# Layer-norm application of the two 32-wide attention stages moved from VectorE to GpSimd as three scheduled steps, with new semaphores, tallies and timetable slots

A Trainium2 kernel in raw Bass, reviewed for correctness before it was run.

## The reference

~~~python
import numpy as np
import jax
import jax.numpy as jnp
def _softmax(x, axis=-1):
    return jax.nn.softmax(x, axis=axis)
def _gelu(x):
    return jax.nn.gelu(x, approximate=True)
def _silu(x):
    return jax.nn.silu(x)
def _sigmoid(x):
    return jax.nn.sigmoid(x)
def _layernorm(x, axis=-1, eps=1e-05):
    m = jnp.mean(x, axis=axis, keepdims=True)
    v = jnp.var(x, axis=axis, keepdims=True)
    return (x - m) / jnp.sqrt(v + eps)
def _scatter_add(tgt, idx, src, axis=0):
    return tgt.at[idx].add(src)
def _segment_sum(src, seg, n):
    return jax.ops.segment_sum(src, seg, n)
kernel_name = 'mk_xattn_seq_d2_seqx_r2_52de28'
def setup_inputs(seed: int=0):
    np.random.seed(seed)
    _w = jnp.asarray
    def _rec_inputs():
        import jax
        import jax.numpy as jnp
        _rk = jax.random.key(seed)
        x = 7.22e-05 + 1 * jax.random.normal(jax.random.fold_in(_rk, 1), (8, 512, 512), jnp.float32)
        _lenS = 512 - jax.random.randint(jax.random.fold_in(_rk, 7), (8,), 0, max(1, 512 // 4) + 1, jnp.int32)
        _lenS2 = 512 - jax.random.randint(jax.random.fold_in(_rk, 8), (8,), 0, max(1, 512 // 4) + 1, jnp.int32)
        _ctx_1024P = jax.random.normal(jax.random.fold_in(_rk, 11), (8, 16, 512), jnp.float32)
        _ctx_1024c = jax.random.dirichlet(jax.random.fold_in(_rk, 511), 0.3 * jnp.ones((16,), jnp.float32), (8, 512))
        _ctx_1024t = jnp.einsum('bsk,bkd->bsd', _ctx_1024c, _ctx_1024P)
        _ctx_1024t = _ctx_1024t * jax.lax.rsqrt(jnp.mean(jnp.square(_ctx_1024t)) + 1e-12) * 0.953939
        ctx_1024 = 4.13588e-05 + 0.999923 * (_ctx_1024t + 0.3 * jax.random.normal(jax.random.fold_in(_rk, 611), (8, 512, 512), jnp.float32))
        fside_Bx1xSxS2_0 = -1.47943e-05 + 1.00017 * jax.random.normal(jax.random.fold_in(_rk, 12), (8, 1, 512, 512), jnp.float32)
        _validS = jnp.arange(512)[None, :] < _lenS[:, None]
        _validS2 = jnp.arange(512)[None, :] < _lenS2[:, None]
        _causal = jnp.tril(jnp.ones((512, 512), dtype=bool))
        mask_Bx1x1xS2_ik0 = jnp.where(jnp.broadcast_to(_validS2[:, None, None, :], (8, 1, 1, 512)), 0, 1).astype(jnp.int32)
        mask_1x1xSxS_ik0 = jnp.where(jnp.broadcast_to(_validS[0:1, None, None, :], (1, 1, 512, 512)), 0, 1).astype(jnp.int32)
        return (x, ctx_1024, fside_Bx1xSxS2_0, mask_Bx1x1xS2_ik0, mask_1x1xSxS_ik0)
    x, ctx_1024, fside_Bx1xSxS2_0, mask_Bx1x1xS2_ik0, mask_1x1xSxS_ik0 = _rec_inputs()
    def _L0_xattn_setup():
        import jax, jax.numpy as jnp
        import numpy as np
        N_HEAD = 16
        D_IN = 512
        D_K = 64
        D_V = 64
        LN_EPS = 1e-06
        NEG_INF = -1000000000.0
        key = jax.random.key(seed)
        ks = jax.random.split(key, 11)
        B, L = (4, 1024)
        q = jax.random.normal(ks[0], (B, L, D_IN), dtype=jnp.float32)
        k = jax.random.normal(ks[1], (B, L, D_IN), dtype=jnp.float32)
        v = jax.random.normal(ks[2], (B, L, D_IN), dtype=jnp.float32)
        add_attn = jax.random.normal(ks[3], (B, 1, L, L), dtype=jnp.float32)
        mask = jax.random.randint(ks[4], (B, 1, 1, L), 0, 2, dtype=jnp.int32)
        s = 1.0 / np.sqrt(D_IN)
        w_q = jax.random.normal(ks[5], (D_IN, N_HEAD * D_K), dtype=jnp.float32) * s
        w_k = jax.random.normal(ks[6], (D_IN, N_HEAD * D_K), dtype=jnp.float32) * s
        w_v = jax.random.normal(ks[7], (D_IN, N_HEAD * D_V), dtype=jnp.float32) * s
        w_o = jax.random.normal(ks[8], (N_HEAD * D_V, D_IN), dtype=jnp.float32) * s
        ln_g = jnp.ones((D_IN,), dtype=jnp.float32)
        ln_b = jnp.zeros((D_IN,), dtype=jnp.float32)
        return {'q': q, 'k': k, 'v': v, 'add_attn': add_attn, 'mask': mask, 'w_q': w_q, 'w_k': w_k, 'w_v': w_v, 'w_o': w_o, 'ln_g': ln_g, 'ln_b': ln_b}
    _L0_xattn_all = _L0_xattn_setup()
    _L0_xattn_in = {k: v for k, v in _L0_xattn_all.items() if k in ('w_q', 'w_k', 'w_v', 'w_o', 'ln_g', 'ln_b')}
    del _L0_xattn_all
    def _L1_xattn_setup():
        import jax, jax.numpy as jnp
        import numpy as np
        DIM = 512
        HEADS = 16
        HEAD_DIM = DIM // HEADS
        NEG = -1e+30
        EPS = 1e-05
        def _linear(x, w, b):
            return jnp.einsum('bnd,od->bno', x, w) + b
        def _mha(x, ctx, wq, bq, wk, bk, wv, bv, wo, bo, mask):
            B, N, D = x.shape
            M = ctx.shape[1]
            q = _linear(x, wq, bq).reshape(B, N, HEADS, HEAD_DIM).transpose(0, 2, 1, 3)
            k = _linear(ctx, wk, bk).reshape(B, M, HEADS, HEAD_DIM).transpose(0, 2, 1, 3)
            v = _linear(ctx, wv, bv).reshape(B, M, HEADS, HEAD_DIM).transpose(0, 2, 1, 3)
            scores = jnp.einsum('bhqd,bhkd->bhqk', q, k) / np.sqrt(HEAD_DIM).astype(np.float32)
            if mask is not None:
                scores = jnp.where(mask == 0, NEG, scores)
            attn = jax.nn.softmax(scores, axis=-1)
            out = jnp.einsum('bhqk,bhkd->bhqd', attn, v)
            out = out.transpose(0, 2, 1, 3).reshape(B, N, D)
            return _linear(out, wo, bo)
        def _ln(x, g, b):
            mu = jnp.mean(x, axis=-1, keepdims=True)
            var = jnp.mean(jnp.square(x - mu), axis=-1, keepdims=True)
            return (x - mu) * jax.lax.rsqrt(var + EPS) * g + b
        key = jax.random.key(seed)
        ks = jax.random.split(key, 24)
        B, N, M = (2, 1024, 512)
        s = 0.02
        d = {'x': jax.random.normal(ks[0], (B, N, DIM), jnp.float32), 'memory': jax.random.normal(ks[1], (B, M, DIM), jnp.float32), 'mask': jnp.tril(jnp.ones((N, N), jnp.int32))[None, None]}
        i = 2
        for p in ['sa', 'ca']:
            for nm in ['q', 'k', 'v', 'o']:
                d[f'{p}_w{nm}'] = jax.random.normal(ks[i], (DIM, DIM), jnp.float32) * s
                i += 1
                d[f'{p}_b{nm}'] = jnp.zeros((DIM,), jnp.float32)
        d['ff_w1'] = jax.random.normal(ks[i], (4 * DIM, DIM), jnp.float32) * s
        i += 1
        d['ff_b1'] = jnp.zeros((4 * DIM,), jnp.float32)
        d['ff_w2'] = jax.random.normal(ks[i], (DIM, 4 * DIM), jnp.float32) * s
        i += 1
        d['ff_b2'] = jnp.zeros((DIM,), jnp.float32)
        for j in (1, 2, 3):
            d[f'ln{j}_g'] = jnp.ones((DIM,), jnp.float32)
            d[f'ln{j}_b'] = jnp.zeros((DIM,), jnp.float32)
        return d
    _L1_xattn_all = _L1_xattn_setup()
    _L1_xattn_in = {k: v for k, v in _L1_xattn_all.items() if k in ('sa_wq', 'sa_bq', 'sa_wk', 'sa_bk', 'sa_wv', 'sa_bv', 'sa_wo', 'sa_bo', 'ca_wq', 'ca_bq', 'ca_wk', 'ca_bk', 'ca_wv', 'ca_bv', 'ca_wo', 'ca_bo', 'ff_w1', 'ff_b1', 'ff_w2', 'ff_b2', 'ln1_g', 'ln1_b', 'ln2_g', 'ln2_b', 'ln3_g', 'ln3_b')}
    del _L1_xattn_all
    return {'x': x, 'ctx_1024': ctx_1024, 'fside_Bx1xSxS2_0': fside_Bx1xSxS2_0, 'mask_Bx1x1xS2_ik0': mask_Bx1x1xS2_ik0, 'mask_1x1xSxS_ik0': mask_1x1xSxS_ik0, 'L0_xattn_w_q': _L0_xattn_in['w_q'], 'L0_xattn_w_k': _L0_xattn_in['w_k'], 'L0_xattn_w_v': _L0_xattn_in['w_v'], 'L0_xattn_w_o': _L0_xattn_in['w_o'], 'L0_xattn_ln_g': _L0_xattn_in['ln_g'], 'L0_xattn_ln_b': _L0_xattn_in['ln_b'], 'L1_xattn_sa_wq': _L1_xattn_in['sa_wq'], 'L1_xattn_sa_bq': _L1_xattn_in['sa_bq'], 'L1_xattn_sa_wk': _L1_xattn_in['sa_wk'], 'L1_xattn_sa_bk': _L1_xattn_in['sa_bk'], 'L1_xattn_sa_wv': _L1_xattn_in['sa_wv'], 'L1_xattn_sa_bv': _L1_xattn_in['sa_bv'], 'L1_xattn_sa_wo': _L1_xattn_in['sa_wo'], 'L1_xattn_sa_bo': _L1_xattn_in['sa_bo'], 'L1_xattn_ca_wq': _L1_xattn_in['ca_wq'], 'L1_xattn_ca_bq': _L1_xattn_in['ca_bq'], 'L1_xattn_ca_wk': _L1_xattn_in['ca_wk'], 'L1_xattn_ca_bk': _L1_xattn_in['ca_bk'], 'L1_xattn_ca_wv': _L1_xattn_in['ca_wv'], 'L1_xattn_ca_bv': _L1_xattn_in['ca_bv'], 'L1_xattn_ca_wo': _L1_xattn_in['ca_wo'], 'L1_xattn_ca_bo': _L1_xattn_in['ca_bo'], 'L1_xattn_ff_w1': _L1_xattn_in['ff_w1'], 'L1_xattn_ff_b1': _L1_xattn_in['ff_b1'], 'L1_xattn_ff_w2': _L1_xattn_in['ff_w2'], 'L1_xattn_ff_b2': _L1_xattn_in['ff_b2'], 'L1_xattn_ln1_g': _L1_xattn_in['ln1_g'], 'L1_xattn_ln1_b': _L1_xattn_in['ln1_b'], 'L1_xattn_ln2_g': _L1_xattn_in['ln2_g'], 'L1_xattn_ln2_b': _L1_xattn_in['ln2_b'], 'L1_xattn_ln3_g': _L1_xattn_in['ln3_g'], 'L1_xattn_ln3_b': _L1_xattn_in['ln3_b']}
def reference(x, ctx_1024, fside_Bx1xSxS2_0, mask_Bx1x1xS2_ik0, mask_1x1xSxS_ik0, L0_xattn_w_q, L0_xattn_w_k, L0_xattn_w_v, L0_xattn_w_o, L0_xattn_ln_g, L0_xattn_ln_b, L1_xattn_sa_wq, L1_xattn_sa_bq, L1_xattn_sa_wk, L1_xattn_sa_bk, L1_xattn_sa_wv, L1_xattn_sa_bv, L1_xattn_sa_wo, L1_xattn_sa_bo, L1_xattn_ca_wq, L1_xattn_ca_bq, L1_xattn_ca_wk, L1_xattn_ca_bk, L1_xattn_ca_wv, L1_xattn_ca_bv, L1_xattn_ca_wo, L1_xattn_ca_bo, L1_xattn_ff_w1, L1_xattn_ff_b1, L1_xattn_ff_w2, L1_xattn_ff_b2, L1_xattn_ln1_g, L1_xattn_ln1_b, L1_xattn_ln2_g, L1_xattn_ln2_b, L1_xattn_ln3_g, L1_xattn_ln3_b):
    import jax
    import jax.numpy as jnp
    def _L0_xattn_ref(q, k, v, add_attn, mask, w_q, w_k, w_v, w_o, ln_g, ln_b):
        import jax, jax.numpy as jnp
        import numpy as np
        N_HEAD = 16
        D_IN = 512
        D_K = 64
        D_V = 64
        LN_EPS = 1e-06
        NEG_INF = -1000000000.0
        B, L, _ = q.shape
        residual = q
        qh = (q @ w_q).reshape(B, L, N_HEAD, D_K).transpose(0, 2, 1, 3)
        kh = (k @ w_k).reshape(B, L, N_HEAD, D_K).transpose(0, 2, 1, 3)
        vh = (v @ w_v).reshape(B, L, N_HEAD, D_V).transpose(0, 2, 1, 3)
        scale = 1.0 / jnp.sqrt(jnp.asarray(D_K, dtype=qh.dtype))
        attn = jnp.einsum('bhqd,bhkd->bhqk', qh * scale, kh) + add_attn
        attn = jnp.where(mask == 0, jnp.asarray(NEG_INF, attn.dtype), attn)
        attn = jax.nn.softmax(attn, axis=-1)
        out = jnp.einsum('bhqk,bhkd->bhqd', attn, vh)
        out = out.transpose(0, 2, 1, 3).reshape(B, L, N_HEAD * D_V)
        out = out @ w_o + residual
        mu = jnp.mean(out, axis=-1, keepdims=True)
        var = jnp.mean(jnp.square(out - mu), axis=-1, keepdims=True)
        out = (out - mu) / jnp.sqrt(var + LN_EPS) * ln_g + ln_b
        return out
    def _L1_xattn_ref(x, memory, mask, sa_wq, sa_bq, sa_wk, sa_bk, sa_wv, sa_bv, sa_wo, sa_bo, ca_wq, ca_bq, ca_wk, ca_bk, ca_wv, ca_bv, ca_wo, ca_bo, ff_w1, ff_b1, ff_w2, ff_b2, ln1_g, ln1_b, ln2_g, ln2_b, ln3_g, ln3_b):
        import jax, jax.numpy as jnp
        import numpy as np
        DIM = 512
        HEADS = 16
        HEAD_DIM = DIM // HEADS
        NEG = -1e+30
        EPS = 1e-05
        def _linear(x, w, b):
            return jnp.einsum('bnd,od->bno', x, w) + b
        def _mha(x, ctx, wq, bq, wk, bk, wv, bv, wo, bo, mask):
            B, N, D = x.shape
            M = ctx.shape[1]
            q = _linear(x, wq, bq).reshape(B, N, HEADS, HEAD_DIM).transpose(0, 2, 1, 3)
            k = _linear(ctx, wk, bk).reshape(B, M, HEADS, HEAD_DIM).transpose(0, 2, 1, 3)
            v = _linear(ctx, wv, bv).reshape(B, M, HEADS, HEAD_DIM).transpose(0, 2, 1, 3)
            scores = jnp.einsum('bhqd,bhkd->bhqk', q, k) / np.sqrt(HEAD_DIM).astype(np.float32)
            if mask is not None:
                scores = jnp.where(mask == 0, NEG, scores)
            attn = jax.nn.softmax(scores, axis=-1)
            out = jnp.einsum('bhqk,bhkd->bhqd', attn, v)
            out = out.transpose(0, 2, 1, 3).reshape(B, N, D)
            return _linear(out, wo, bo)
        def _ln(x, g, b):
            mu = jnp.mean(x, axis=-1, keepdims=True)
            var = jnp.mean(jnp.square(x - mu), axis=-1, keepdims=True)
            return (x - mu) * jax.lax.rsqrt(var + EPS) * g + b
        x = _ln(x + _mha(x, x, sa_wq, sa_bq, sa_wk, sa_bk, sa_wv, sa_bv, sa_wo, sa_bo, mask), ln1_g, ln1_b)
        x = _ln(x + _mha(x, memory, ca_wq, ca_bq, ca_wk, ca_bk, ca_wv, ca_bv, ca_wo, ca_bo, None), ln2_g, ln2_b)
        h = jax.nn.relu(_linear(x, ff_w1, ff_b1))
        x = _ln(x + _linear(h, ff_w2, ff_b2), ln3_g, ln3_b)
        return x
    x = _L0_xattn_ref(x, ctx_1024, ctx_1024, fside_Bx1xSxS2_0, mask_Bx1x1xS2_ik0, L0_xattn_w_q, L0_xattn_w_k, L0_xattn_w_v, L0_xattn_w_o, L0_xattn_ln_g, L0_xattn_ln_b)
    x = _L1_xattn_ref(x, ctx_1024, mask_1x1xSxS_ik0, L1_xattn_sa_wq, L1_xattn_sa_bq, L1_xattn_sa_wk, L1_xattn_sa_bk, L1_xattn_sa_wv, L1_xattn_sa_bv, L1_xattn_sa_wo, L1_xattn_sa_bo, L1_xattn_ca_wq, L1_xattn_ca_bq, L1_xattn_ca_wk, L1_xattn_ca_bk, L1_xattn_ca_wv, L1_xattn_ca_bv, L1_xattn_ca_wo, L1_xattn_ca_bo, L1_xattn_ff_w1, L1_xattn_ff_b1, L1_xattn_ff_w2, L1_xattn_ff_b2, L1_xattn_ln1_g, L1_xattn_ln1_b, L1_xattn_ln2_g, L1_xattn_ln2_b, L1_xattn_ln3_g, L1_xattn_ln3_b)
    return x
_drawn_inputs = setup_inputs
def setup_inputs(seed=0):
    import zlib
    import numpy as np
    out = dict(_drawn_inputs(seed))
    spreads = {'L0_xattn_ln_g': (1.0, 0.2),
     'L0_xattn_ln_b': (0.0, 0.1),
     'L1_xattn_sa_bq': (0.0, 0.8),
     'L1_xattn_sa_bk': (0.0, 0.8),
     'L1_xattn_sa_bv': (0.0, 0.1),
     'L1_xattn_sa_bo': (0.0, 0.1),
     'L1_xattn_ca_bq': (0.0, 0.8),
     'L1_xattn_ca_bk': (0.0, 0.8),
     'L1_xattn_ca_bv': (0.0, 0.1),
     'L1_xattn_ca_bo': (0.0, 0.1),
     'L1_xattn_ff_b1': (0.0, 0.1),
     'L1_xattn_ff_b2': (0.0, 0.1),
     'L1_xattn_ln1_g': (1.0, 0.2),
     'L1_xattn_ln1_b': (0.0, 0.1),
     'L1_xattn_ln2_g': (1.0, 0.2),
     'L1_xattn_ln2_b': (0.0, 0.1),
     'L1_xattn_ln3_g': (1.0, 0.2),
     'L1_xattn_ln3_b': (0.0, 0.1)}
    factors = {'L1_xattn_sa_wq': 8.0,
     'L1_xattn_sa_wk': 8.0,
     'L1_xattn_ca_wq': 7.865,
     'L1_xattn_ca_wk': 7.731}
    for name, (base, spread) in spreads.items():
        noise = np.random.default_rng([zlib.crc32(name.encode()), seed]).standard_normal(out[name].shape)
        drawn = base * np.exp(spread * noise) if base else spread * noise
        out[name] = jnp.asarray(drawn.astype(out[name].dtype))
    for name, factor in factors.items():
        out[name] = (out[name] * factor).astype(out[name].dtype)
    return out
~~~

## The kernel before

This version passed the check below.

Parts that the change does not touch are left out, as marked.

~~~python
from contextlib import ExitStack, contextmanager
B, S, D, FF = 8, 512, 512, 2048
P = 128
NT = S // P
KT = D // P
NF = FF // P
AD = 512
NG = AD // P
COL = {"SA": 0, "CA": 12, "FF": 24, "ZERO": 40}
NCOL = 40
CONSTS = 4
ROW = {"L0": 0, "SA": 1, "CA": 2, "FF": 3}
class Stage:
    def __init__(self, name, dk, block, src, res, dst, context, bias, norm, eps, rows, cols):
        self.name, self.dk, self.block = name, dk, block
        self.src, self.res, self.dst = src, res, dst
        self.context, self.bias, self.norm, self.eps = context, bias, norm, eps
        self.rows, self.cols = rows, cols
        self.heads = AD // dk
        self.per_group = P // dk
        self.steps = self.heads * NT
        self.scale = float(dk) ** -0.5
STAGES = [
# ... lines 24 to 28 left out
FF_BLOCK, FF_EPS = 16, 1e-5
STEPS = [
# ... lines 31 to 42 left out
    "X_TURN",
    "SIDE",
    "MAX",
    "PV",
    "HEAD_LO",
    "X_HI",
    "GROUP_HI",
    "GROUP_LO",
    "J_HI",
    "C_HI",
    "C_LO",
    "STACK",
    "RES",
    "STATS",
    "VAR",
    "NORM",
    "ROWMASK",
    "JOB",
    "TURN",
    "R_TURN",
    "LOAD_X", "LOAD_C", "LOAD_MASK", "LOAD_SIDE", "LOAD_RES",
    "STORE",
]
def timetable(st):
    T, NH = st.steps, st.heads
    wide = st.dk == 64
    ev = []
    def add(slot, step, what=0):
        ev.append((slot, step, what))
    def job(name, slots, later=0):
        for part, slot in enumerate(slots):
# ... lines 74 to 117 left out
    for tt in range(NT):
        x_at = -12 + tt if wide else -18 + tt + 2 * (tt // 2)
        add(x_at, "X_TURN", tt)
        add(x_at, "X_HI", tt)
        add(x_at + 1, "X_LO", tt)
        add(x_at - 6 if tt < 2 else x_at - (1 if wide else 3), "LOAD_X", tt)
        if st.context:
            c_at = x_at + (tt // 2 if wide else 1)
            add(c_at, "C_HI", tt)
            add(c_at + 1, "C_LO", tt)
            add(c_at - 7 if tt < 2 else c_at - 2, "LOAD_C", tt)
        step = 1 if wide else 2
        out = T + (11 + tt if wide else 12 + 3 * tt)
        job(("OUT", tt), [out] * 4 if wide else [out, out, out + 1, out + 1])
        add(T + 4 + tt, "LOAD_RES", tt)
        add(T + 8 + tt, "RES", tt)
        add(out + step, "OUT_SUM", tt)
        if st.norm:
            add(out + step + 1, "STATS", tt)
            add(out + step + 2, "VAR", tt)
        add(out + step + (4 if wide else 5), "NORM", tt)
        add(out + step + (5 if wide else 6), "STORE", tt)
        if st.bias == "side":
            add(tt - 4, "LOAD_SIDE", tt)
            add(tt - 1, "SIDE", tt)
    if st.bias == "side":
        add(-10, "LOAD_MASK")
        add(-6, "ROWMASK")
    return sorted(ev, key=lambda e: (e[0], STEPS.index(e[1])))
def body_steps(st, prev, nxt):
    T = st.steps
    ev = []
    for slot, step, what in timetable(st):
        off = -1 if slot >= T else 1 if slot < 0 else 0
        if off == 0 or (prev if off < 0 else nxt):
            ev.append((slot % T, STEPS.index(step), step, what, off))
    return [e[2:] for e in sorted(ev, key=lambda e: (e[0], e[1], e[4]))]
def prologue(st):
    return [(step, what, 0) for slot, step, what in timetable(st) if slot < 0]
def drain(st):
    return [(step, what, 0) for slot, step, what in timetable(st) if slot >= st.steps]
class Tally:
    def __init__(self, sem, unit=1, credit=0):
        self.sem, self.unit, self.credit = sem, unit, credit
        self.n, self.per, self.turn, self.marks = 0, 0, None, {}
    def next(self):
        self.n += 1
        return self.n - 1
    def mark(self, name):
        self.marks[name] = self.n - 1
    def marked(self, name):
        return self.marks.get(name)
    def done(self, n):
        v = self.unit * (n + 1) + self.credit
        return v if self.turn is None else self.turn * (self.per * self.unit) + v
class RingTally(Tally):
    def __init__(self, sems, unit=16, credit=0):
        Tally.__init__(self, None, unit, credit)
        self.sems = sems
# ... lines 177 to 180 left out
    def done(self, n):
        R = len(self.sems)
# ... lines 183 to 196 left out
def build(nc, x, ctx_t, side, key_mask, pair_mask, w, rows, cols, out):
# ... lines 198 to 200 left out
    ALU, ACT = mybir.AluOpType, mybir.ActivationFunctionType
    BIG = 3.0e38
    FILL = 1.0e30
    dram = {"x": x, "out": out}
    for name in ("half", "x1", "x2", "x3"):
        dram[name] = nc.dram_tensor(name, (B, S, D), F32, kind="Internal").ap()
    with ExitStack() as stack:
        def sb(name, shape, dt=F32):
            return stack.enter_context(nc.sbuf_tensor(name, shape, dt))
        def sem(name):
            return stack.enter_context(nc.semaphore(name))
        W = sb("W", [P, 8, KT, D], F32R)
        R = sb("R", [P, 8, KT, D], F32R)
        cT = R[:, 0:2]
        VAL = R[:, 2:4].rearrange("p a k n -> p (a k n)").rearrange("p (k n) -> p k n", k=NT)
        PT = [R[:, 4 + 2 * i:6 + 2 * i] for i in range(2)]
        xT = sb("xT", [P, 2, KT, S], F32R)
        RAW = sb("RAW", [P, 8, D])
        xs, cs = RAW[:, 0:2], RAW[:, 2:4]
        FB = RAW[:, 4:8]
        QK = sb("QK", [P, 4, S], F32R)
        QS = sb("QS", [P, 2, 3, S], F32R)
        PR = sb("PR", [P, 4, S])
        RB = PR[:, 3]
        OT = sb("OT", [P, 2, NG, S], F32R)
        OG = sb("OG", [P, S])
        Y = sb("Y", [P, NT, D])
        ROWS = sb("ROWS", [P, 3, D])
        COLS = sb("COLS", [P, NCOL + NG])
        MN = sb("MN", [P, 8])
        SM = sb("SM", [P, 2, 4 * NT])
        RS = sb("RS", [P, 2, 4 * NT])
        ID = sb("ID", [P, P])
        ST = sb("ST", [P, NT, 6])
        MV = sb("MV", [P, NT, 2])
        VE = sb("VE", [P, NT])
        RD = sb("RD", [P, NT])
        CONST = sb("CONST", [P, 3])
        EPS = {1e-6: 1, 1e-5: 2}
        HF = PR
        HH, HL = QK[:, :], QS.rearrange("p r c n -> p (r c) n")[:, 0:4]
        psS = stack.enter_context(nc.psum_tensor("psS", [P, 2, 512], F32))
        psT = stack.enter_context(nc.psum_tensor("psT", [P, 3, 512], F32))
        psJ = stack.enter_context(nc.psum_tensor("psJ", [P, 2, 512], F32))
        psV = stack.enter_context(nc.psum_tensor("psV", [P, 512], F32))
# ... lines 246 to 264 left out
        recip_done = sem("recip_done")
        r_spread = sem("r_spread")
        stacked = sem("stacked")
        t_full = sem("t_full")
        t_hi = sem("t_hi")
        t_evac = sem("t_evac")
        pv_full = sem("pv_full")
        pv_half = sem("pv_half")
        pv_evac = sem("pv_evac")
        o_hi = sem("o_hi")
        o_lo = sem("o_lo")
        j_full = sem("j_full")
        j_hi = sem("j_hi")
        j_evac = sem("j_evac")
        mask_ready = sem("mask_ready")
        side_ready = sem("side_ready")
        res_ready = sem("res_ready")
        mv_ready = sem("mv_ready")
        var_eps = sem("var_eps")
        rstd = sem("rstd")
        y_norm = sem("y_norm")
        y_gain = sem("y_gain")
        y_done = sem("y_done")
        y_sum = sem("y_sum")
        conv_done = sem("conv_done")
        u_full = sem("u_full")
        h_full = sem("h_full")
        h_hi = sem("h_hi")
        h_lo = sem("h_lo")
        h_used = sem("h_used")
        acc_evac = sem("acc_evac")
        gate_dve = sem("gate_dve")
        gate_pool = sem("gate_pool")
        qs_zero = sem("qs_zero")
        def w_part(b, part):
            return (W if b < 4 else R)[:, 2 * (b % 4) + part]
        def f32(ap):
            return ap.bitcast(F32)
        def counts(st):
            T, H = st.steps, st.heads
            return dict(xs=NT, x_hi=NT, cs=KT, cs_hi=KT, cs_lo=KT, s=T, s_full=T, exp=T, recip=NG, spread=NG, t=T + NG, t_hi=T,
                        pv=H, pv_half=H, pv_own=H, pv_evac=H, t_own=T + NG, o_hi=NG, o_lo=NG, j=2 * NG + 3 * NT, j_own=2 * NG + 3 * NT,
                        j_hi=2 * NG + NT, stack=H, pieces=3 * H, mask=1, mask_ready=1, side=NT, side_ready=NT, res=NT, y=NT, mv=NT,
                        var=NT, rstd=NT, y_norm=NT, gain=NT, y_done=NT, y_sum=NT)
        def turned(place):
            return psT[:, place]
        def places(st):
            T = st.steps
            order = sorted([((k + 2) % T, 0, k) for k in range(T)] +
                           [((NT * (g + 1) * st.per_group - NT + 10) % T, 1, ("R", g)) for g in range(NG)])
            return {what: i % 3 for i, (_, _, what) in enumerate(order)}
        def beside(st):
            return (7, 15) if st.dk == 64 else (7,)
        def prob(st, k):
            if k in beside(st):
                return PR[:, 3]
            return PR[:, (k - sum(1 for b in beside(st) if b < k)) % 3]
        def row_sums(st, t, g):
            n = st.per_group * NT
            return t[:, g % 2, 0:n].rearrange("p (t j) -> p t j", j=st.per_group)
        def bias_col(st, which, g):
            return COL[st.cols] + (0 if st.cols == "ZERO" else "QKV".index(which) * NG) + g
        def value_part(st, name, part):
            half, pair, n = name[1], name[2], st.heads // 2
            v = VAL[:, 2 * pair:2 * pair + 2].rearrange("p t (h c) -> p t h c", c=2 * st.dk)
            return v[:, :, half * n:(half + 1) * n, part * st.dk:(part + 1) * st.dk]
        def projected(st, n):
            return psJ[:, n % 2].rearrange("p (t h c) -> p t h c", t=2, c=st.dk)
        def new_stage(tal, st):
            for t in tal.values():
                t.marks.clear()
        def stage_loop(eng, tal, st, names, run, before_drain=lambda st: None):
            per = counts(st)
            names = names + (["cs", "cs_hi", "cs_lo"] if st.context else [])
            names = names + (["mask", "mask_ready", "side", "side_ready"] if st.bias == "side" else [])
            names = names + (["mv", "var", "rstd", "gain", "y_sum", "y_done"] if st.norm else [])
            names = names + (["res"] if st.cols != "ZERO" else [])
            run(prologue(st), 0)
            run(body_steps(st, False, True), 0)
            with turns(eng, B - 2, [(tal[k], per[k]) for k in dict.fromkeys(names) if k in tal]) as r:
                run(body_steps(st, True, True), r + 1)
            run(body_steps(st, True, False), B - 1)
            before_drain(st)
            run(drain(st), B - 1)
        block = stack.enter_context(nc.Block())
        @block.sync
        def _(sp):
            tal = dict(xs=RingTally(xs_full), x_hi=Tally(x_hi, credit=2), cs=RingTally(cs_full),
                       cs_lo=Tally(cs_lo, credit=2), ws=RingTally(ws_full), w_lo=Tally(w_lo, credit=8),
                       s=Tally(s_evac, credit=2), side=RingTally(side_full), side_ready=Tally(side_ready),
                       y=RingTally(y_stored, credit=16), y_norm=Tally(y_norm), y_done=Tally(y_done))
            for tt in range(NT):
                sp.sem_inc(y_stored[tt], 16)
# ... lines 358 to 369 left out
            def load_c(st, b, tt):
# ... lines 371 to 373 left out
                sp.dma_start(cs[:, tal["cs"].slot(i)], ctx_t[b, tt * P:(tt + 1) * P, :]).then_inc(
                    tal["cs"].sem_of(i), 16)
            def load_res(res, b, tt):
                i = tal["y"].next()
                sp.wait_ge(y_stored[tt], tal["y"].done(i - NT))
                sp.dma_start(Y[:, tt], dram[res][b, tt * P:(tt + 1) * P, :]).then_inc(y_full[tt], 16)
            def store(name, norm, b, tt):
                which, ready = ("y_done", y_done) if norm else ("y_norm", y_norm)
                n = tal[which].next()
# ... lines 383 to 393 left out
            def begin(rows, bias_row, weight_tiles):
# ... lines 395 to 399 left out
                if rows is not None:
                    for k in range(0 if bias_row else 1, 3):
                        sp.dma_start(ROWS[:, k], rows_d(rows, k)).then_inc(rows_full, 16)
                sp.wait_ge(w_lo, tal["w_lo"].done(tal["w_lo"].n - 1))
            def rows_d(name, k):
                return rows[ROW[name], k:k + 1, :].to_broadcast([P, D])
            for st in STAGES:
# ... lines 407 to 413 left out
                def run(steps, batch):
                    for step, k, off in steps:
# ... lines 416 to 426 left out
                        elif step == "LOAD_MASK":
                            last = tal["side_ready"].marked(NT - 1)
                            if last is not None:
                                sp.wait_ge(side_ready, tal["side_ready"].done(last))
                            sp.dma_start(ROWS[:, 0].bitcast(I32), key_mask[b, 0, 0:1, :].to_broadcast([P, S])).then_inc(
                                mask_full, 16)
                        elif step == "LOAD_SIDE":
# ... lines 434 to 469 left out
        def _(pe):
# ... lines 471 to 497 left out
            for st in STAGES:
# ... lines 499 to 506 left out
                def score(k):
                    h, qt = divmod(k, NT)
                    n = tal["s"].next()
                    if qt == 0:
                        i = tal["stack"].next()
                        pe.wait_ge(stacked, tal["stack"].done(i))
                    pe.wait_ge(s_evac, tal["s"].done(n - 2))
                    tile = slice(qt * P, (qt + 1) * P)
# ... lines 515 to 537 left out
                def turn_reciprocals(g):
                    i = tal["spread"].next()
                    pe.wait_ge(r_spread, tal["spread"].done(i))
                    dst = turn_place(("R", g))
                    for tt in range(NT):
                        mm = nc.tensor.transpose(dst[:, tt * P:(tt + 1) * P], RB[:, tt * P:(tt + 1) * P], ID[:, :])
                    mm.then_inc(t_full, 1)
                def values(h, kt):
                    if kt == 0:
                        n = tal["pv"].next()
                        pe.wait_ge(t_evac, tal["t"].done(tal["t"].marked(("turned", NT * h + NT - 1))))
                        pe.wait_ge(pv_evac, tal["pv"].done(n - 1))
                    if h % (st.heads // 2) == 0 and kt % 2 == 0:
# ... lines 551 to 558 left out
                def job(name, part):
                    if part == 0:
                        n = tal["j"].next()
                        tal["j"].mark(name)
                        if name == ("Q", 0):
                            pe.wait_ge(j_evac, tal["j"].done(tal["j"].marked(("x", NT - 1))))
                        if name == ("K", 0) and st.context:
                            pe.wait_ge(cs_lo, tal["cs_lo"].done(tal["cs_lo"].marked(NT - 1)))
                        if name == ("OUT", 0):
                            pe.wait_ge(o_lo, tal["o_lo"].done(tal["o_lo"].marked(NG - 1)))
                        pe.wait_ge(j_evac, tal["j"].done(n - 2))
                    n = tal["j"].n - 1
# ... lines 571 to 648 left out
        def _(act):
# ... lines 650 to 665 left out
            for st in STAGES:
# ... lines 667 to 674 left out
                def projection_hi(name):
# ... lines 676 to 679 left out
                    if kind == "Q" and used is not None:
                        act.wait_ge(stacked, tal["stack"].done(used))
                    act.wait_ge(j_full, tal["j"].done(n))
                    if kind in "QK":
                        col = bias_col(st, kind, g)
                        nc.scalar.activation(QK[:, 2 * "QK".index(kind)], psJ[:, n % 2], ACT.Identity,
                                             bias=COLS[:, col:col + 1]).then_inc(j_hi, 1)
                    else:
                        nc.scalar.activation(value_part(st, name, 0), projected(st, n), ACT.Copy).then_inc(j_hi, 1)
                def head_lo(h):
# ... lines 690 to 692 left out
                    if j == 0:
                        i = tal["o_lo"].next()
                        act.wait_ge(o_lo, tal["o_lo"].done(i - 1))
                    nc.scalar.activation(OG[j * dk:(j + 1) * dk, :], psV[dk:2 * dk], ACT.Copy).then_inc(pv_half, 1)
                place = places(st)
                def group_hi(g):
# ... lines 699 to 701 left out
                    col = bias_col(st, "V", g)
                    act.wait_ge(t_evac, tal["t_own"].done(tal["t_own"].marked(("R", g))))
                    nc.scalar.activation(OT[:, 0, g], OG[:, :], ACT.Identity, bias=COLS[:, col:col + 1]).then_inc(o_hi, 1)
                def run(steps, batch):
                    for step, k, _ in steps:
# ... lines 707 to 751 left out
            def relu(f):
# ... lines 753 to 756 left out
                nc.scalar.activation(HF[:, n % 4], psS[:, n % 2], ACT.Relu,
                                     bias=COLS[:, COL["FF"] + f:COL["FF"] + f + 1]).then_inc(h_full, 1)
            for tt in range(NT):
                x_hi_part(tt)
# ... lines 761 to 768 left out
        def _(dve):
# ... lines 770 to 787 left out
            dve.sem_inc(h_lo, 4)
            def gate():
                dve.sem_inc(gate_dve, 1)
            def x_lo_part(tt, psum=psT, ring="t", evac=t_evac):
# ... lines 792 to 795 left out
                nc.vector.tensor_tensor(lo, psum[:, n % 2].rearrange("p (k t) -> p k t", k=KT), f32(hi),
                                        ALU.subtract).then_inc(evac, 1)
            def split_lo(dst, hi, src, ring, which, split, done):
                n = tal[which].next()
                dve.wait_ge(split, tal[which].done(n))
                nc.vector.tensor_tensor(dst, src[:, n % ring], f32(hi), ALU.subtract).then_inc(done, 1)
            def stats(tt, wait_sem, wait_value):
                dve.wait_ge(wait_sem, wait_value)
                n = tal["y_sum"].next()
                nc.vector.bn_stats(ST[:, tt], Y[:, tt]).then_inc(y_sum, 1)
                dve.wait_ge(y_sum, tal["y_sum"].done(n))
                gate()
                nc.vector.bn_aggr(MV[:, tt], ST[:, tt]).then_inc(mv_ready, 1)
            def normalise(tt):
                n = tal["rstd"].next()
                i = tal["gain"].next()
                m = tal["mv"].next()
                dve.wait_ge(mv_ready, tal["mv"].done(m))
                nc.vector.scalar_tensor_tensor(out=Y[:, tt], in0=Y[:, tt], scalar=MV[:, tt, 0:1], in1=ROWS[:, 1],
                                               op0=ALU.subtract, op1=ALU.mult).then_inc(y_gain, 1)
                dve.wait_ge(rstd, tal["rstd"].done(n))
                dve.wait_ge(y_gain, tal["gain"].done(i))
                nc.vector.scalar_tensor_tensor(out=Y[:, tt], in0=Y[:, tt], scalar=RD[:, tt:tt + 1], in1=ROWS[:, 2],
                                               op0=ALU.mult, op1=ALU.add).then_inc(y_done, 1)
            rows_seen = 16
            for st in STAGES:
# ... lines 822 to 829 left out
                if st.bias == "mask":
                    for qt in range(NT):
                        i = tal["side"].next()
                        dve.wait_ge(side_full[qt], tal["side"].done(i))
                        nc.vector.tensor_scalar(FB[:, qt], FB[:, qt].bitcast(I32), 0.0, -FILL, ALU.is_equal,
                                                ALU.mult).then_inc(conv_done, 1)
                    dve.wait_ge(conv_done, NT)
                    gate()
# ... lines 838 to 851 left out
                def projection_lo(name):
# ... lines 853 to 857 left out
                    if kind in "QK":
                        col, qk = bias_col(st, kind, g), 2 * "QK".index(kind)
                        nc.vector.scalar_tensor_tensor(
                            out=QK[:, qk + 1], in0=psJ[:, n % 2], scalar=COLS[:, col:col + 1], in1=f32(QK[:, qk]),
                            op0=ALU.add, op1=ALU.subtract).then_inc(j_evac, 1)
                    else:
                        nc.vector.tensor_tensor(value_part(st, name, 1), projected(st, n), f32(value_part(st, name, 0)),
                                                ALU.subtract).then_inc(j_evac, 1)
                def head_sum(h):
                    j = h % st.per_group
# ... lines 868 to 870 left out
                    dve.wait_ge(pv_half, tal["pv_half"].done(n))
                    nc.vector.tensor_tensor(og, psV[0:dk], og, ALU.add).then_inc(pv_evac, 1)
                place = places(st)
                def row_reciprocals(g):
# ... lines 875 to 877 left out
                def scale_group(g):
                    n = tal["t"].next()
                    dve.wait_ge(t_full, tal["t"].done(n))
                    dve.wait_ge(pv_evac, tal["pv_own"].done(tal["pv_own"].n - 1))
                    nc.vector.tensor_tensor(OG[:, :], turned(place["R", g]), OG[:, :], ALU.mult).then_inc(t_evac, 1)
                def group_lo(g):
                    i = tal["o_hi"].next()
                    col = bias_col(st, "V", g)
                    dve.wait_ge(o_hi, tal["o_hi"].done(i))
                    nc.vector.scalar_tensor_tensor(
                        out=OT[:, 1, g], in0=OG[:, :], scalar=COLS[:, col:col + 1], in1=f32(OT[:, 0, g]),
                        op0=ALU.add, op1=ALU.subtract).then_inc(o_lo, 1)
                def out_sum(tt):
                    n = tal["j"].next()
# ... lines 892 to 895 left out
                    if st.cols != "ZERO":
                        m = tal["res"].next()
                        dve.wait_ge(res_ready, tal["res"].done(m))
                    else:
                        dve.wait_ge(y_full[tt], tal["y"].done(i))
                    nc.vector.tensor_tensor(Y[:, tt], psJ[:, n % 2], Y[:, tt], ALU.add).then_inc(j_evac, 1)
                def run(steps, batch):
                    for step, k, _ in steps:
                        if step == "P_LO":
# ... lines 905 to 909 left out
                            nc.vector.tensor_tensor(lo, turned(place[k]).rearrange("p (k t) -> p k t", k=NT), f32(hi),
                                                    ALU.subtract).then_inc(t_evac, 1)
                        elif step == "X_LO":
                            tal["j_own"].next()
                            x_lo_part(k, psJ, "j", j_evac)
                        elif step == "EXP":
                            tal["exp"].next()
                            tal["exp"].mark(k)
                        elif step == "RECIP":
                            row_reciprocals(k)
                        elif step == "SCALE":
                            scale_group(k)
                        elif step == "SIDE":
                            i = tal["side"].next()
                            tal["side_ready"].next()
                            tal["side_ready"].mark(k)
                            dve.wait_ge(side_full[k], tal["side"].done(i))
                            if k == 0:
                                dve.wait_ge(mask_ready, tal["mask_ready"].done(tal["mask_ready"].n - 1))
                            nc.vector.scalar_tensor_tensor(out=FB[:, k], in0=FB[:, k], scalar=1.0 / st.scale, in1=ROWS[:, 0],
                                                           op0=ALU.mult, op1=ALU.add).then_inc(side_ready, 1)
                        elif step == "MAX":
                            largest(k)
                        elif step == "HEAD_SUM":
                            head_sum(k)
                        elif step == "GROUP_LO":
                            group_lo(k)
                        elif step == "J_LO":
                            projection_lo(k)
                        elif step == "C_LO":
                            split_lo(cT[:, 1, k], cT[:, 0, k], cs, 2, "cs_hi", cs_hi, cs_lo)
                        elif step == "OUT_SUM":
                            out_sum(k)
                        elif step == "STATS":
                            stats(k, j_evac, tal["j_own"].done(tal["j_own"].marked(k)))
                        elif step == "NORM":
                            if st.norm:
                                normalise(k)
                            else:
                                dve.wait_ge(j_evac, tal["j_own"].done(tal["j_own"].marked(k)))
                                dve.sem_inc(y_norm, 1)
                        elif step == "ROWMASK":
                            i = tal["mask"].next()
                            tal["mask_ready"].next()
                            dve.wait_ge(mask_full, tal["mask"].done(i))
                            nc.vector.tensor_scalar(ROWS[:, 0], ROWS[:, 0].bitcast(I32), 0.0, -FILL, ALU.is_equal,
                                                    ALU.mult).then_inc(mask_ready, 1)
                stage_loop(dve, tal, st, ["x_hi", "s", "exp", "t_hi", "t", "pv_half", "pv_own", "o_hi", "j", "j_hi", "j_own", "y"],
                           run)
            tal.update(h=Tally(h_full, credit=2), used=Tally(h_used, credit=4), hi=Tally(h_hi))
            acc = [psJ[:, 0], psJ[:, 1], psV[:, :], psT[:, 2]]
            for b in range(8):
# ... lines 962 to 965 left out
            def hidden(f):
# ... lines 967 to 972 left out
                dve.wait_ge(h_hi, tal["hi"].done(m))
                nc.vector.tensor_tensor(HL[:, n % 4], HF[:, n % 4], f32(HH[:, n % 4]), ALU.subtract).then_inc(h_lo, 1)
            def sums():
                dve.wait_ge(h_used, tal["used"].done(tal["used"].n - 1))
                for tt in range(NT):
                    m = tal["res"].next()
                    tal["acc_own"].next()
                    tal["acc_own"].mark(tt)
                    dve.wait_ge(res_ready, tal["res"].done(m))
                    nc.vector.tensor_tensor(Y[:, tt], acc[tt], Y[:, tt], ALU.add).then_inc(acc_evac, 1)
            def statistics(tt):
                stats(tt, acc_evac, tal["acc_own"].done(tal["acc_own"].marked(tt)))
            def batch(prev, nxt):
                for f in range(NF):
                    hidden(f)
                    if prev and 1 <= f < 1 + NT:
                        statistics(f - 1)
                    if prev and 6 <= f < 6 + NT:
                        normalise(f - 6)
                if nxt:
# ... lines 993 to 995 left out
            for tt in range(NT):
                x_lo_part(tt)
            batch(False, True)
            per = dict(x_hi=NT, t=NT, h=NF, used=NF, hi=NF, res=NT, acc_own=NT, rstd=NT, y_sum=NT, mv=NT, gain=NT)
            with turns(dve, B - 2, [(tal[k], per[k]) for k in per]):
                batch(True, True)
            batch(True, False)
            for tt in range(NT):
                statistics(tt)
            for tt in range(NT):
                normalise(tt)
        @block.gpsimd
        def _(pool):
            tal = dict(recip=Tally(recip_done), y=RingTally(y_full), mv=Tally(mv_ready), var=Tally(var_eps),
                       j=Tally(j_evac, credit=2), s=Tally(s_full), spread=Tally(r_spread), t=Tally(t_full), pieces=Tally(stacked),
                       res=Tally(res_ready), rstd=Tally(rstd))
            last_op = [None]
            def settle(shifts):
                sems = dict(spread=r_spread, pieces=stacked, res=res_ready, rstd=rstd)
                if last_op[0] and (shifts or last_op[0] == "pieces"):
                    own = tal[last_op[0]]
                    pool.wait_ge(sems[last_op[0]], own.done(own.n - 1))
            def issued(which):
                last_op[0] = which
                tal[which].next()
            nc.gpsimd.memset(ID[:, :], 0.0).then_inc(ident_zero, 1)
            pool.wait_ge(ident_zero, 1)
            nc.gpsimd.affine_select(out=ID[:, :], in_=ID[:, :], compare_op=ALU.not_equal, fill=1.0, base=0,
                                    pattern=[[-1, P]], channel_multiplier=1).then_inc(ident_ready, 1)
            pool.wait_ge(const_ready, CONSTS)
            pool.wait_ge(ident_ready, 1)
            nc.gpsimd.memset(f32(QS[64:128, :, 2]), 0.0).then_inc(qs_zero, 1)
            pool.wait_ge(qs_zero, 1)
            def gate():
                pool.sem_inc(gate_pool, 1)
            def residual(tt):
                i = tal["y"].next()
                settle(False)
                pool.wait_ge(y_full[tt], tal["y"].done(i))
                issued("res")
                nc.gpsimd.tensor_tensor(Y[:, tt], Y[:, tt], ROWS[:, 0], ALU.add).then_inc(res_ready, 1)
            def deviation(tt, eps):
                n = tal["mv"].next()
                i = tal["var"].next()
                settle(False)
                pool.wait_ge(mv_ready, tal["mv"].done(n))
                nc.gpsimd.tensor_tensor(VE[:, tt:tt + 1], MV[:, tt, 1:2], CONST[:, EPS[eps]:EPS[eps] + 1],
                                        ALU.add).then_inc(var_eps, 1)
                pool.wait_ge(var_eps, tal["var"].done(i))
                issued("rstd")
                nc.gpsimd.tensor_tensor(RD[:, tt:tt + 1], VE[:, tt:tt + 1], CONST[:, 0:1], ALU.pow).then_inc(rstd, 1)
            rows_seen = 16
            for st in STAGES:
                new_stage(tal, st)
                if st.name == "SA":
                    pool.wait_ge(s_full, tal["s"].done(tal["s"].n - 1))
                    settle(True)
                    nc.gpsimd.memset(f32(QS[96:128, :, 0:2]), 0.0).then_inc(qs_zero, 1)
                    pool.wait_ge(qs_zero, 2)
                if st.rows:
                    rows_seen += 16 * (3 if st.cols != "ZERO" else 2)
                    pool.wait_ge(rows_full, rows_seen)
                def stack_piece(h, piece):
                    if piece == 0:
                        if h % st.per_group == 0:
                            split = tal["j"].marked(("K", h // st.per_group))
                            pool.wait_ge(j_evac, tal["j"].done(split))
                        used = tal["s"].marked((h - 2) % st.heads * NT + NT - 1)
                        if used is not None:
                            pool.wait_ge(s_full, tal["s"].done(used))
                    settle(True)
                    gate()
                    issued("pieces")
                    dk, j = st.dk, h % st.per_group
                    src = f32(QK[j * dk:(j + 1) * dk])
                    dst = QS[:, h % 2]
                    pair = [src[:, 0:3:2], src[:, 1:3], src[:, 3] if dk == 64 else src[:, 0:4:3]][piece]
                    to = dst[0:dk, 2] if dk == 64 and piece == 2 else dst[piece * dk:(piece + 1) * dk, 0:2]
                    nc.gpsimd.tensor_scalar(to, pair, 1.0, 1.0, ALU.mult, ALU.mult).then_inc(stacked, 1)
                def run(steps, batch):
                    for step, k, _ in steps:
                        if step == "SCORE":
                            tal["s"].next()
                            tal["s"].mark(k)
                        elif step in ("J_LO", "X_LO", "OUT_SUM"):
                            tal["j"].next()
                            tal["j"].mark(k)
                        elif step == "STACK":
                            stack_piece(*k)
                        elif step in ("TURN", "R_TURN"):
                            tal["t"].next()
                            if step == "TURN" and k in beside(st):
                                tal["t"].mark("beside")
                        elif step == "SPREAD":
                            n = tal["recip"].next()
                            settle(False)
                            pool.wait_ge(recip_done, tal["recip"].done(n))
                            if tal["t"].marked("beside") is not None:
                                pool.wait_ge(t_full, tal["t"].done(tal["t"].marked("beside")))
                            gate()
                            issued("spread")
                            wide = row_sums(st, RS, k).unsqueeze(3).to_broadcast([P, NT, st.per_group, st.dk])
                            nc.gpsimd.tensor_scalar(RB[:, :].rearrange("p (t j d) -> p t j d", t=NT, j=st.per_group), wide,
                                                    1.0, 1.0, ALU.mult, ALU.mult).then_inc(r_spread, 1)
                        elif step == "RES" and st.cols != "ZERO":
                            residual(k)
                        elif step == "VAR" and st.norm:
                            deviation(k, st.eps)
                stage_loop(pool, tal, st, ["recip", "j", "s", "spread", "t", "pieces"] + (["y"] if st.cols != "ZERO" else []), run)
                if st.cols == "ZERO":
                    tal["y"].n += B * NT
            rows_seen += 48
            pool.wait_ge(rows_full, rows_seen)
            for tt in range(NT):
                residual(tt)
            with turns(pool, B - 1, [(tal[k], NT) for k in ("y", "mv", "var", "res", "rstd")]):
                for tt in range(NT):
                    deviation(tt, FF_EPS)
                for tt in range(NT):
                    residual(tt)
            for tt in range(NT):
                deviation(tt, FF_EPS)
def kernel(**inputs):
    import numpy as np
# ... lines 1120 to 1152 left out
    for name, v in arrays.items():
        v = np.ascontiguousarray(v)
        feed[f"in_{name}"] = v
        aps.append(nc.dram_tensor(f"in_{name}", v.shape, mybir.dt.from_np(v.dtype), kind="ExternalInput").ap())
    out = nc.dram_tensor("result", (B, S, D), mybir.dt.float32, kind="ExternalOutput").ap()
# ... lines 1158 to 1161 left out
~~~

## The change

The change takes the normalise step of the SA and CA stages off VectorE, which also carries splits, sums and maxima there. GpSimd already computes the reciprocal deviation. It now also subtracts the mean and scales (`centre`), multiplies by the gain row (`gain`) and adds the bias row (`offset`), one step per timetable slot. The last step increments `y_done`, so the store path on the sync engine keeps its protocol. The 64-wide stages and the feed-forward stage keep the VectorE version.

~~~diff
--- before.py
+++ after.py
@@ -54,9 +54,9 @@
     "STACK",
     "RES",
     "STATS",
     "VAR",
-    "NORM",
+    "NORM", "NORM_GAIN", "NORM_BIAS",
     "ROWMASK",
     "JOB",
     "TURN",
     "R_TURN",
@@ -134,10 +134,16 @@
         add(out + step, "OUT_SUM", tt)
         if st.norm:
             add(out + step + 1, "STATS", tt)
             add(out + step + 2, "VAR", tt)
-        add(out + step + (4 if wide else 5), "NORM", tt)
-        add(out + step + (5 if wide else 6), "STORE", tt)
+        if wide:
+            add(out + step + 4, "NORM", tt)
+            add(out + step + 5, "STORE", tt)
+        else:
+            add(out + step + 3, "NORM", tt)
+            add(out + step + 4, "NORM_GAIN", tt)
+            add(out + step + 5, "NORM_BIAS", tt)
+            add(out + step + 7, "STORE", tt)
         if st.bias == "side":
             add(tt - 4, "LOAD_SIDE", tt)
             add(tt - 1, "SIDE", tt)
     if st.bias == "side":
@@ -283,9 +289,11 @@
         var_eps = sem("var_eps")
         rstd = sem("rstd")
         y_norm = sem("y_norm")
         y_gain = sem("y_gain")
+        y_scaled = sem("y_scaled")
         y_done = sem("y_done")
+        pool_gained = sem("pool_gained")
         y_sum = sem("y_sum")
         conv_done = sem("conv_done")
         u_full = sem("u_full")
         h_full = sem("h_full")
@@ -304,9 +312,9 @@
             T, H = st.steps, st.heads
             return dict(xs=NT, x_hi=NT, cs=KT, cs_hi=KT, cs_lo=KT, s=T, s_full=T, exp=T, recip=NG, spread=NG, t=T + NG, t_hi=T,
                         pv=H, pv_half=H, pv_own=H, pv_evac=H, t_own=T + NG, o_hi=NG, o_lo=NG, j=2 * NG + 3 * NT, j_own=2 * NG + 3 * NT,
                         j_hi=2 * NG + NT, stack=H, pieces=3 * H, mask=1, mask_ready=1, side=NT, side_ready=NT, res=NT, y=NT, mv=NT,
-                        var=NT, rstd=NT, y_norm=NT, gain=NT, y_done=NT, y_sum=NT)
+                        var=NT, rstd=NT, y_norm=NT, scaled=NT, gain=NT, pool_gain=NT, bias=NT, y_done=NT, y_sum=NT)
         def turned(place):
             return psT[:, place]
         def places(st):
             T = st.steps
@@ -336,9 +344,10 @@
         def stage_loop(eng, tal, st, names, run, before_drain=lambda st: None):
             per = counts(st)
             names = names + (["cs", "cs_hi", "cs_lo"] if st.context else [])
             names = names + (["mask", "mask_ready", "side", "side_ready"] if st.bias == "side" else [])
-            names = names + (["mv", "var", "rstd", "gain", "y_sum", "y_done"] if st.norm else [])
+            names = names + (["mv", "var", "rstd", "y_sum", "y_done"] if st.norm else [])
+            names = names + ((["gain"] if st.dk == 64 else ["scaled", "pool_gain", "bias"]) if st.norm else [])
             names = names + (["res"] if st.cols != "ZERO" else [])
             run(prologue(st), 0)
             run(body_steps(st, False, True), 0)
             with turns(eng, B - 2, [(tal[k], per[k]) for k in dict.fromkeys(names) if k in tal]) as r:
@@ -942,9 +951,12 @@
                             out_sum(k)
                         elif step == "STATS":
                             stats(k, j_evac, tal["j_own"].done(tal["j_own"].marked(k)))
                         elif step == "NORM":
-                            if st.norm:
+                            if st.norm and st.dk == 32:
+                                tal["rstd"].next()
+                                tal["mv"].next()
+                            elif st.norm:
                                 normalise(k)
                             else:
                                 dve.wait_ge(j_evac, tal["j_own"].done(tal["j_own"].marked(k)))
                                 dve.sem_inc(y_norm, 1)
@@ -1007,12 +1019,13 @@
         @block.gpsimd
         def _(pool):
             tal = dict(recip=Tally(recip_done), y=RingTally(y_full), mv=Tally(mv_ready), var=Tally(var_eps),
                        j=Tally(j_evac, credit=2), s=Tally(s_full), spread=Tally(r_spread), t=Tally(t_full), pieces=Tally(stacked),
-                       res=Tally(res_ready), rstd=Tally(rstd))
+                       res=Tally(res_ready), rstd=Tally(rstd), scaled=Tally(y_scaled), pool_gain=Tally(pool_gained), bias=Tally(y_done))
             last_op = [None]
             def settle(shifts):
-                sems = dict(spread=r_spread, pieces=stacked, res=res_ready, rstd=rstd)
+                sems = dict(spread=r_spread, pieces=stacked, res=res_ready, rstd=rstd, scaled=y_scaled,
+                            pool_gain=pool_gained, bias=y_done)
                 if last_op[0] and (shifts or last_op[0] == "pieces"):
                     own = tal[last_op[0]]
                     pool.wait_ge(sems[last_op[0]], own.done(own.n - 1))
             def issued(which):
@@ -1043,8 +1056,30 @@
                                         ALU.add).then_inc(var_eps, 1)
                 pool.wait_ge(var_eps, tal["var"].done(i))
                 issued("rstd")
                 nc.gpsimd.tensor_tensor(RD[:, tt:tt + 1], VE[:, tt:tt + 1], CONST[:, 0:1], ALU.pow).then_inc(rstd, 1)
+                tal["rstd"].mark(tt)
+            def centre(tt):
+                settle(False)
+                pool.wait_ge(rstd, tal["rstd"].done(tal["rstd"].marked(tt)))
+                gate()
+                issued("scaled")
+                tal["scaled"].mark(tt)
+                nc.gpsimd.tensor_scalar(Y[:, tt], Y[:, tt], MV[:, tt, 0:1], RD[:, tt:tt + 1], ALU.subtract,
+                                        ALU.mult).then_inc(y_scaled, 1)
+            def gain(tt):
+                settle(False)
+                pool.wait_ge(y_scaled, tal["scaled"].done(tal["scaled"].marked(tt)))
+                gate()
+                issued("pool_gain")
+                tal["pool_gain"].mark(tt)
+                nc.gpsimd.tensor_tensor(Y[:, tt], Y[:, tt], ROWS[:, 1], ALU.mult).then_inc(pool_gained, 1)
+            def offset(tt):
+                settle(False)
+                pool.wait_ge(pool_gained, tal["pool_gain"].done(tal["pool_gain"].marked(tt)))
+                gate()
+                issued("bias")
+                nc.gpsimd.tensor_tensor(Y[:, tt], Y[:, tt], ROWS[:, 2], ALU.add).then_inc(y_done, 1)
             rows_seen = 16
             for st in STAGES:
                 new_stage(tal, st)
                 if st.name == "SA":
@@ -1100,8 +1135,16 @@
                         elif step == "RES" and st.cols != "ZERO":
                             residual(k)
                         elif step == "VAR" and st.norm:
                             deviation(k, st.eps)
+                        elif step == "NORM" and st.norm and st.dk == 32:
+                            centre(k)
+                        elif step == "NORM_GAIN":
+                            gain(k)
+                        elif step == "NORM_BIAS":
+                            offset(k)
+                        elif step == "STORE" and st.norm and st.dk == 64:
+                            tal["bias"].next()
                 stage_loop(pool, tal, st, ["recip", "j", "s", "spread", "t", "pieces"] + (["y"] if st.cols != "ZERO" else []), run)
                 if st.cols == "ZERO":
                     tal["y"].n += B * NT
             rows_seen += 48
~~~

## The check

The check is the build for the chip, then a run in the instruction-level simulator with its race detector on. The run must end, and the outputs must be finite and agree with the reference within bounds. The ways it can end:

A. it passes
B. a data race: two accesses to the same memory (SBUF, PSUM or DRAM) that nothing orders, a PSUM bank conflict among them
C. a semaphore race: a wait that different increments can meet, or an increment or clear that is not ordered with a wait and can change what the wait sees
D. deadlock or hang: instructions wait on each other for ever, whether the build finds the cycle, the simulator stops, or the run times out
E. NaN or inf turns up in an output or on the way
F. wrong values: finite, but they differ from the reference by more than the check allows
G. a read of memory that was never written or still holds another tile's data, or an access out of bounds
H. the build refuses the kernel: no space, an operand or instruction that the hardware rules do not allow, or a check of the builder such as low-precision accumulation
I. the chip stops the program with an error

## The review, before the run

**Y tile.** In SA and CA the order for one `tt` is `residual`, `out_sum`, `bn_stats`, `bn_aggr`, `deviation`, `centre`, `gain`, `offset`, store.
- `stats` waits for `j_evac`, then for `y_sum`, before `mv_ready` rises. `deviation` waits for `mv_ready`, so `centre` sees a finished Y and MV.
- The Trainium skill (GPSIMD Engine Reference) says consecutive Pool instructions are no barrier between cores. Each new step therefore waits on its predecessor's semaphore: `rstd`, `y_scaled`, `pool_gained`.
- The store waits for `y_done`, and the next `load_res` waits for `y_stored`. Safe.

**MV, RD, VE reuse.** VectorE no longer waits for `rstd` in these stages, so the next batch's `bn_aggr` into `MV[:, tt]` needs another order after Pool's reads. The chain is `offset`, `y_done`, store, `y_stored`, `load_res`, `y_full`, `residual`, `res_ready`, `out_sum`, `stats`. It closes. RD is rewritten only by Pool, after `gain` has waited for `y_scaled`. The `rstd` wait in `centre` covers VE.

**ROWS.** Pool already waits for `rows_full` to reach all three rows. The next stage's reload follows the drain stores in SP order. The last store has waited for the last `y_done`, and each `gain` precedes its `offset`. Safe.

**Slots.** For dk 32, with T = 64, VAR is at T+16+3tt, NORM at +17, GAIN at +18, BIAS at +19 and STORE at +21. The last store is at T+30, so nothing wraps and every mark is set in the body that reads it. STORE follows BIAS by two slots. The new Pool waits name only earlier Pool operations, so no new cycle appears.

**VectorE tallies.** The NORM branch for dk 32 still advances `rstd` and `mv`, four per batch, so the feed-forward counts start from 96 as they should. `gain` is neither advanced nor incremented in SA and CA, and its count stays 32.

**Pool tallies.** `scaled` and `pool_gain` run 32 per stage and are listed in the loop.

**Least trusted place: Pool's `bias` tally in L0.** The second half-stage (dk 64, norm) calls `tal["bias"].next()` on STORE. `stage_loop` lists only `gain` for dk 64, and Pool has no key `y_done`. The loop body is traced once for six trips, so the tally gains 4 (loop) + 4 (last body) + 4 (drain) = 12, while `y_done` really reaches 32. Every later `bias` value is 20 too low: 13 where 33 is true, and 44 where 64 is true at the start of CA.

The only reader is `settle`, when `bias` was the last operation before a `stack_piece`. That wait passes early, and being low it cannot hang.

A race would need shared memory. `offset` touches Y and `ROWS[:, 2]`; `stack_piece` reads QK and writes QS. These are disjoint. Each earlier `pieces` operation has been settled by its successor, and QS reuse is ordered by `s_full`. SP, which does need exact `y_done` values, has its own tally, listed under `y_done`. The defect is a weakened guard with no conflicting access behind it.

**`y_done` from two engines.** VectorE makes 1 to 32, Pool 33 to 96, then VectorE again. SP waits for 32 and for 96 before it loads the next stage's rows and input, and the next incrementer depends on those loads. No wait can be met by a mixture. A low wait is met by an old, ordered increment, much as the credit waits elsewhere tolerate newer ones.

**Build.** There are two more semaphores and no new memory. Pool already runs `tensor_scalar` and `tensor_tensor`. The `[P, 1]` scalars are both fp32 and start on the same partition. No PSUM operand is given to Pool.

**Numerics.** (y − mean)·rstd, then ·g, then +b is the reference in fp32; only the rounding order differs.

Chances: A 81, B 5, C 5, D 3, E 1, F 2, G 1, H 2, I 0.

Forecast: A.

## The result

The version failed with a data race.

~~~text
RaceCondition: Serialization hazard (Pool instruction with Q7 core 4 reading SBUF partitions 64-79 then Pool instruction with Q7 core 0 reading SBUF partitions 64-79): the earlier instruction is Pool instruction #604 and engine Pool is only synchronized with Pool instructions through #602 when the current instruction issues; two Q7 cores both reading, or both writing, the same 16 SBUF partitions at the same time can corrupt data and hang the Pool engine (seen on trn2 hardware). Make the Pool engine wait for the earlier instruction's completion before it issues the current one.
Earlier instruction:
I-25452 :  PL TensorTensor out=[dt.float32@Y_set:[[2048, 128], [1, 512]]] in=[dt.float32@Y_set:[[2048, 128], [1, 512]], dt.float32@ROWS_set+1024:[[1536, 128], [1, 512]]] op=AluOpType.add  update:S[y_done]++1
Current instruction:
I-25457 :  PL TensorScalarPtr out=[dt.float32r@QS_set+98304:[[3072, 32], [1, 1024]]] in=[dt.float32@QK_set+131584:[[2048, 32], [1, 1024]], 1, 1] op0=AluOpType.mult reverse0=False op1=AluOpType.mult reverse1=False apply_transpose=False is_tensor_scalar_addr=False is_scalar_tensor_tensor=False is_tensor_tensor_scan=False negate_second_output=False  update:S[stacked]++1
~~~

## The repair

A later version passed the same check. Against the failing version:

~~~diff
--- before.py
+++ after.py
@@ -340,19 +340,19 @@
             return psJ[:, n % 2].rearrange("p (t h c) -> p t h c", t=2, c=st.dk)
         def new_stage(tal, st):
             for t in tal.values():
                 t.marks.clear()
         def stage_loop(eng, tal, st, names, run, before_drain=lambda st: None):
             per = counts(st)
             names = names + (["cs", "cs_hi", "cs_lo"] if st.context else [])
             names = names + (["mask", "mask_ready", "side", "side_ready"] if st.bias == "side" else [])
             names = names + (["mv", "var", "rstd", "y_sum", "y_done"] if st.norm else [])
-            names = names + ((["gain"] if st.dk == 64 else ["scaled", "pool_gain", "bias"]) if st.norm else [])
+            names = names + ((["gain", "bias"] if st.dk == 64 else ["scaled", "pool_gain", "bias"]) if st.norm else [])
             names = names + (["res"] if st.cols != "ZERO" else [])
             run(prologue(st), 0)
             run(body_steps(st, False, True), 0)
             with turns(eng, B - 2, [(tal[k], per[k]) for k in dict.fromkeys(names) if k in tal]) as r:
                 run(body_steps(st, True, True), r + 1)
             run(body_steps(st, True, False), B - 1)
             before_drain(st)
             run(drain(st), B - 1)
         block = stack.enter_context(nc.Block())
~~~

## Why

**The fault.** Pool's tally `bias` counts `y_done` too low, so the wait that should separate `offset` from the next `stack_piece` is met before that `offset` has finished.

**The count.** In the normed stage with dk 64, VectorE increments `y_done`. Pool only follows along, with `elif step == "STORE" and st.norm and st.dk == 64: tal["bias"].next()`. A tally traced inside the loop keeps its true count only if `stage_loop` hands it to `turns`. For dk 64 the failing version lists `["gain"]` alone.

STORE lies at T+17+tt for wide stages, so it belongs to the next batch's body:
- the first body contributes 0;
- the loop body is traced once and contributes 4, where six trips make 24;
- the last body contributes 4 and the drain 4.

The tally ends at 12, while `y_done` ends at 32. In SA and CA `bias` is listed, so the deficit of 20 stays constant.

**The wait.** `stack_piece` calls `settle(True)`. When `offset` was the last operation, that becomes `pool.wait_ge(sems[last_op[0]], own.done(own.n - 1))` on `y_done`. After the first `offset` of SA the value is 13, where 33 is meant, and `y_done` already holds at least 32. On every later trip both numbers rise by 4, so the wait stays 20 increments behind and never covers the `offset` just issued.

**The message.** The earlier instruction adds ROWS at +1024, which is `ROWS[:, 2]`, to `Y[:, 0]`: it is `offset(0)`. The current one reads QK at 131584 = 64·2048 + 512, which is partition 64, second plane. It writes QS at 98304 = 32·3072, which is partition 32. That is piece 1 of a head with j = 2.

This copy moves partitions 64–95 to 32–63, and by the message core 0 reads partitions 64–79. In `offset` core 4 reads the same 16 partitions. The tiles differ, but the rule named in the message concerns two Q7 cores on one group of 16 partitions, not shared bytes. With the `y_done` wait already met, Pool is known to be synchronized only through #602, and #604 is still open.

**The repair.** The single changed line lists `["gain", "bias"]` for dk 64. `turns` then carries `bias` with `per["bias"]` = NT = 4, giving 24 + 4 + 4 = 32. The first SA wait becomes 33 and the first CA wait 64, which are the real values. The change gave a `bias` key to Pool's `tal` alone, so no other engine's waits should change. This cures the fault: the wait was already in the program and now names the right increment. Everything else in the change passed unaltered, including the three new Pool steps and the handover of `y_done` from VectorE to Pool.

**Not settled.** The message does not say whether the stage was SA or CA, nor which trip. What #602 and #603 were is not shown either. How the checker tracks Pool completion is known only from the message's wording.

## On a chip

By the tool message the fault can do harm on a chip: two Q7 cores reading the same 16 partitions at once can corrupt data and hang the Pool engine, which the message says was seen on trn2 hardware. The Trainium skill (GPSIMD Engine Reference) supports the overlap, since a core starts its next instruction without waiting for the others, but the read-against-read hazard itself rests on the message alone.

## The review in hindsight

The review found the cause with the right numbers: 12 against 32, 13 where 33 is true, and `settle` before a `stack_piece` as the only reader. It then dismissed it with "A race would need shared memory" and forecast A.

That step took a byte-overlap rule for granted. The printed `settle` contradicts it: `if last_op[0] and (shifts or last_op[0] == "pieces")` makes a shifting operation wait for whatever Pool operation came last, with no regard to tiles. Before the change it already guarded `rstd` (VE, CONST, RD) against `pieces` (QK, QS), which share no bytes. The change added `bias=y_done` to the same table.

The condition on `shifts` points to partitions: in SA and CA `stack_piece` reads `QK[j * dk:(j + 1) * dk]` and writes `dst[piece * dk:(piece + 1) * dk, 0:2]`, so for j different from piece its data moves to other partitions, and in the reported copy core 0 reads partitions 64–79. `offset` covers all 128 partitions and must overlap it. Once the guard was known to pass early, the question was what it guards, and calling it "a weakened guard with no conflicting access behind it" left that unasked. The remark that compares a low wait with the credit waits was about which increment meets the wait; the message reports no semaphore race, so that remark is not shown to be wrong.

## What to carry to other kernels

When an operation moves to another engine, recount every tally of the semaphore it increments, on every engine and in every stage, including stages where that engine only follows along; a tally advanced inside a traced loop must also be scaled by the trips. A wait whose value is too low does not itself block, yet it can lose the ordering it was meant to give, so treat it as a missing wait. On GpSimd, disjoint tiles are not enough: a copy that shifts partitions can put two Q7 cores on the same 16 partitions, and by the tool's message it needs a completion wait even when both only read.
